# A change to a kernel

A Trainium2 kernel in raw Bass. Each change is traced through the code before it is run; then its result is given, and at the end why.

## The inputs

The reference program's inputs, by name, type and shape:

~~~text
L0_attn_normalized_resid_pre: float32 [16, 512, 128]
L0_attn_Qs: float32 [16, 128, 64]
L0_attn_Qbs: float32 [16, 64]
L0_attn_Ks: float32 [16, 128, 64]
L0_attn_Kbs: float32 [16, 64]
L0_attn_Vs: float32 [16, 128, 64]
L0_attn_Vbs: float32 [16, 64]
L0_attn_O: float32 [16, 64, 128]
L0_attn_Ob: float32 [128]
L0_ffn_w_gate: float32 [352, 128]
L0_ffn_w_up: float32 [352, 128]
L0_ffn_w_down: float32 [128, 352]
~~~

## The kernel

This version passes the check below. Parts that the changes do not touch are left out, as marked.

~~~python
import concourse.bass as bass
from concourse import mybir
from contextlib import ExitStack
def preln_block_kernel(nc, x, wq, bq, wk, bk, wv, bv, wo, bo, w_gate, w_up, w_down, out):
    f32, f32r, i32 = mybir.dt.float32, mybir.dt.float32r, mybir.dt.int32
    bf16 = mybir.dt.bfloat16
    ALU, ACT, AX = mybir.AluOpType, mybir.ActivationFunctionType, mybir.AxisListType
    NB, SEQ, D = x.shape
    NH, _, DH = wq.shape
    NI = w_gate.shape[0]
    P = 128
    NT = SEQ // P
    NPAIR = NH // 2
    HEADS, PAIRS, GROUPS, TILES = NB * NH, NB * NPAIR, NB * NH // 4, NB * NT
    ICH = [(a, min(P, NI - a)) for a in range(0, NI, P)]
    BLK = 16
    XBLK, HBLK = D // BLK, NI // BLK
    EPS, MASKED = 1e-5, -1e30
    ROUND = 1.5 * 2 ** 22
    SHRINK = 1 - 2.0 ** -22
    EXPONENT = 0x7F800000
    S_CHUNKS = [[(3, 0, 512)], [(2, 0, 384), (0, 384, 128)], [(1, 0, 256)]]
    T_CHUNKS = [[(0, 0, 512)], [(1, 0, 384), (3, 384, 128)], [(2, 0, 256)]]
    CHUNK_AT, CHUNK_LEN = [0, 512, 1024], [512, 512, 256]
    P_AT = {j: CHUNK_AT[c] + o for c, ch in enumerate(T_CHUNKS) for j, o, _ in ch}
    PLEN = sum(CHUNK_LEN)
    FIN, OPROJ, ZT, PV, SCORE, MAXT, MAXS, PROJ = 22, 23, 24, 25, 26, 30, 31, 33
    VPROJ, XT, XNORM, XSTAT, LOAD = 34, 35, 36, 37, 39
    FSTAT, FSCALE, FQUANT, FUP, FH1, FH2, FTR, FDOWN = 7, 6, 5, 4, 3, 2, 1, 0
    PERIOD = 2 * NH
    TURNS = NB // 2 - 1
    xv = x.rearrange("b (j p) d -> b p j d", p=P)
    ov = out.rearrange("b (j p) d -> (b j) p d", p=P)
    ctx = ExitStack()
    with ctx:
        def sb(name, shape, dt=f32):
            return ctx.enter_context(nc.sbuf_tensor(name, shape, dt))
        def sem(name):
            return ctx.enter_context(nc.semaphore(name))
        wq_in = sb("wq_in", [P, NH, DH])
        wk_in = sb("wk_in", [P, NH, DH])
        wv_in = sb("wv_in", [P, NH, DH])
        bq_row = sb("bq_row", [1, NH * DH])
        bk_row = sb("bk_row", [1, NH * DH])
        bv_row = sb("bv_row", [1, NH * DH])
        wo_sb = sb("wo_sb", [P, NPAIR, D])
        bo_col = sb("bo_col", [P, 1])
        wg_in = sb("wg_in", [P, len(ICH), D])
        wu_in = sb("wu_in", [P, len(ICH), D])
        wd_in = sb("wd_in", [P, NI])
        ident = sb("ident", [P, P])
        diff = sb("diff", [P, P])
        unit0 = sb("unit0", [1, P])
        mask = sb("mask", [P, SEQ], bf16)
        half_pow = sb("half_pow", [P, NT])
        qa = sb("qa", [P, P])
        ka = sb("ka", [P, P])
        a_hi = sb("a_hi", [P, NH, P], f32r)
        a_lo = sb("a_lo", [P, NH, P], f32r)
        va_hi = sb("va_hi", [P, NH * DH], f32r)
        va_lo = sb("va_lo", [P, NH * DH], f32r)
        wgT = sb("wgT", [P, NI])
        wuT = sb("wuT", [P, NI])
        wdT = sb("wdT", [P, len(ICH), D])
        x_in = sb("x_in", [P, 2, NT, D])
        xstat = sb("xstat", [P, NT, 6])
        xmv = sb("xmv", [P, NT, 2])
        xvar = sb("xvar", [P, NT])
        xrstd = sb("xrstd", [P, NT])
# ... lines 70 to 73 left out
        q_lo = sb("q_lo", [P, 8, SEQ], f32r)
        v1 = sb("v1", [P, 2, NT, NH, DH + 1])
        rowmax = sb("rowmax", [P, 2, 4 * NT])
        negmax = sb("negmax", [4 * NT, 2, P], f32r)
# ... lines 78 to 90 left out
        xqT = sb("xqT", [P, P])
        th = sb("th", [P, NI])
        ha = sb("ha", [P, NI])
        hh = sb("hh", [P, NI])
        hq = sb("hq", [P, NI])
        hqT = sb("hqT", [P, len(ICH), P])
        y_out = sb("y_out", [P, 2, D])
        q_max = sb("q_max", [P, HBLK])
        q_scale = sb("q_scale", [P, HBLK])
        q_rec = sb("q_rec", [P, HBLK])
        q_y = sb("q_y", [P, NI])
        q_e = sb("q_e", [P, NI])
        bank = [ctx.enter_context(nc.psum_tensor(f"bank{i}", [P, 512], f32)) for i in range(8)]
        s_bank, t_bank = bank[0:2], bank[2:4]
        aux, zb, acc = bank[4:6], bank[6], bank[7]
        passed = sem("passed")
        ld_w, ld_f = sem("ld_w"), sem("ld_f")
        consts_set, diff_set = sem("consts_set"), sem("diff_set")
        dve_set = sem("dve_set")
        prep_pe, prep_act, prep_dve = sem("prep_pe"), sem("prep_act"), sem("prep_dve")
        wquant = sem("wquant")
        x_loaded, x_stats, x_rstd, x_normed = sem("x_loaded"), sem("x_stats"), sem("x_rstd"), sem("x_normed")
        xt_done, xhi_done, xlo_done = sem("xt_done"), sem("xhi_done"), sem("xlo_done")
        v_done, v_taken = sem("v_done"), sem("v_taken")
        proj_done, qhi_done, qlo_done = sem("proj_done"), sem("qhi_done"), sem("qlo_done")
        s_done = [sem(f"s_done{c}") for c in range(3)]
        s_maxed = [sem(f"s_maxed{c}") for c in range(3)]
        maxt_done, neg_done, neg_placed = sem("maxt_done"), sem("neg_done"), sem("neg_placed")
        t_done = [sem(f"t_done{c}") for c in range(3)]
        exp_done = [sem(f"exp_done{c}") for c in range(3)]
        masked, pv_done, z_normed = sem("masked"), sem("pv_done"), sem("z_normed")
        zt_done, zt_taken, o_done, attn_taken = sem("zt_done"), sem("zt_taken"), sem("o_done"), sem("attn_taken")
        fin_done, x1_done = sem("fin_done"), sem("x1_done")
        f_stats, f_rstd, f_quant = sem("f_stats"), sem("f_rstd"), sem("f_quant")
        xqt_done, xqt_taken = sem("xqt_done"), sem("xqt_taken")
        gate_done, tanh_done, gate_taken = sem("gate_done"), sem("tanh_done"), sem("gate_taken")
        up_done, h_done, hquant = sem("up_done"), sem("h_done"), sem("hquant")
        ht_done, ht_taken, down_done, y_done = sem("ht_done"), sem("ht_taken"), sem("down_done"), sem("y_done")
        stored = [sem("stored0"), sem("stored1")]
        class Slot:
            def __init__(self, t, turn=None):
                self.t, self.turn = t, turn
            def due(self, lead, limit, every=1, phase=0):
                n = self.t + lead - phase
                if n % every:
                    return None
                k = n // every
                if self.turn is None and not 0 <= k < limit:
                    return None
                return k
            def n(self, k, every=1, each=1):
                if self.turn is None:
                    return each * k
                return self.turn * (each * PERIOD // every) + each * k
        def wait(eng, s, sm, k, every=1, each=1):
            if s.turn is None:
                if k > 0:
                    eng.wait_ge(sm, each * k)
            else:
                assert k > 0
                eng.wait_ge(sm, s.n(k, every, each))
        def wait_alone(eng, s, sm, k, every=1, each=1):
            wait(eng, s, sm, k, every, each)
            eng.sem_inc(passed, 1)
        def walk(eng, do):
            for t in range(-LOAD, 0):
                do(Slot(t))
            with eng.Fori(0, TURNS) as turn:
                for t in range(PERIOD):
                    do(Slot(t, turn))
            for t in range(TURNS * PERIOD, HEADS):
                do(Slot(t))
        def aux_users(s):
            users = []
            def add(kind, k, sm, every=1):
                if k is not None:
                    users.append((kind, k, sm, every))
            add("fin", s.due(FIN, NB, NH, NH - 1), x1_done, NH)
            add("xqT", s.due(FUP, TILES, 4), xqt_taken, 4)
            add("hqT", s.due(FTR, TILES, 4), ht_taken, 4)
            add("down", s.due(FDOWN, TILES, 4), y_done, 4)
            add("maxT", s.due(MAXT, GROUPS, 4, 3), neg_done, 4)
            add("xT", s.due(XT, NB, NH), xlo_done, NH)
            vc = s.due(VPROJ, NB * NH)
            if vc is not None and vc % NH < 2 * NT:
                add("v", vc // NH * 2 * NT + vc % NH, v_taken, 2)
            add("proj", s.due(PROJ, HEADS), qlo_done, 1)
            add("gate", s.due(FUP, TILES, 4), gate_taken, 4)
            add("up", s.due(FUP, TILES, 4), h_done, 4)
            add("zT", s.due(ZT, PAIRS, 2, 1), zt_taken, 2)
            return users
        aux_at, in_turn = {}, 0
# ... lines 183 to 189 left out
        assert in_turn % 2 == 0
        def aux_of(s, kind):
            return aux[aux_at[s.t, kind] % 2]
        def wait_aux_free(s, kind):
            at = aux_at[s.t, kind]
            if at < 2:
                return
            t, (_, k, sm, every) = users_seen[at - 2]
            if s.turn is None and 0 <= t < PERIOD:
                k += (TURNS - 1) * PERIOD // every
            wait(nc.tensor, s, sm, k + 1, every)
        block = ctx.enter_context(nc.Block())
        @block.sync
        def _(sp):
            sp.sem_inc(stored[0], 16)
            sp.sem_inc(stored[1], 16)
            for dst, src in ((wq_in, wq), (wk_in, wk), (wv_in, wv)):
                sp.dma_start(dst[:, :, :], src.rearrange("h d k -> d h k")).then_inc(ld_w, 16)
            for dst, src in ((bq_row, bq), (bk_row, bk), (bv_row, bv)):
                sp.dma_start(dst[:, :], src.rearrange("(o h) k -> o (h k)", o=1)).then_inc(ld_w, 16)
            sp.dma_start(wo_sb[:, :, :], wo.rearrange("(p a) k d -> (a k) p d", a=2)).then_inc(ld_w, 16)
            sp.dma_start(bo_col[:, :], bo.rearrange("(d o) -> d o", o=1)).then_inc(ld_w, 16)
            for dst, src in ((wg_in, w_gate), (wu_in, w_up)):
                for c, (a, m) in enumerate(ICH):
                    sp.dma_start(dst[0:m, c, :], src[a:a + m, :]).then_inc(ld_f, 16)
            sp.dma_start(wd_in[:, :], w_down).then_inc(ld_f, 16)
            def do(s):
                b = s.due(LOAD, NB, NH)
                if b is not None:
                    src = xv[b] if s.turn is None else xv[s.n(b, NH) & (NB - 1)]
                    wait_alone(sp, s, x1_done, b - 1, NH)
                    sp.dma_start(x_in[:, b % 2, :, :], src).then_inc(x_loaded, 16)
                g = s.due(MAXT, GROUPS, 4, 3)
                if g is not None:
                    wait_alone(sp, s, neg_done, g + 1, 4)
                    wait(sp, s, qlo_done, 4 * g + 4, 1)
                    at = 4 * (g % 2)
                    sp.dma_start(q_lo[0:1, at:at + 4, :].bitcast(f32),
                                 negmax[:, g % 2, :].bitcast(f32)).then_inc(neg_placed, 16)
                f = s.due(FDOWN, TILES, 4)
                if f is not None:
                    dst = ov[f] if s.turn is None else ov[s.n(f, 4)]
                    wait_alone(sp, s, y_done, f + 1, 4)
                    sp.dma_start(dst, y_out[:, f % 2, :]).then_inc(stored[f % 2], 16)
            walk(sp, do)
            sp.wait_ge(stored[0], 16 * (TILES // 2 + 1))
            sp.wait_ge(stored[1], 16 * (TILES // 2 + 1))
        @block.gpsimd
        def _(pool):
            nc.gpsimd.memset(ident[:, :], 1.0)
            nc.gpsimd.memset(half_pow[:, :], -0.5)
            nc.gpsimd.memset(unit0[:, :], 0.0)
            nc.gpsimd.memset(mask[:, :], 0.0)
            pool.drain()
            nc.gpsimd.memset(unit0[0:1, 0:1], 1.0)
            nc.gpsimd.affine_select(ident[:, :], ident[:, :], pattern=[[-1, P]], compare_op=ALU.is_equal,
                                    fill=0.0, base=0, channel_multiplier=1)
            nc.gpsimd.affine_select(mask[:, SEQ - P:SEQ], mask[:, SEQ - P:SEQ], pattern=[[-1, P]],
                                    compare_op=ALU.is_ge, fill=MASKED, base=0, channel_multiplier=1)
            pool.drain()
            nc.gpsimd.tensor_copy(diff[:, :], ident[:, :])
            pool.drain()
            nc.gpsimd.memset(diff[0:1, :], -1.0)
            pool.drain()
            nc.gpsimd.memset(diff[:, 0:1], 0.0)
            pool.drain()
            pool.sem_inc(consts_set, 1)
            def do(s):
                h = s.due(SCORE, HEADS)
                b = s.due(XSTAT, NB, NH)
                f = s.due(FSTAT, TILES, 4)
                if b is not None:
                    wait_alone(pool, s, x_stats, b + 1, NH)
                    nc.gpsimd.tensor_scalar(xvar[:, :], xmv[:, :, 1], EPS, None, ALU.add)
                    pool.drain()
                    nc.gpsimd.tensor_tensor(xrstd[:, :], xvar[:, :], half_pow[:, :], ALU.pow).then_inc(x_rstd, 1)
                if f is not None:
                    wait_alone(pool, s, f_stats, f + 1, 4)
                    nc.gpsimd.tensor_scalar(fvar[:, :], fmv[:, 1:2], EPS, None, ALU.add)
                    pool.drain()
                    nc.gpsimd.tensor_tensor(frstd[:, :], fvar[:, :], half_pow[:, 0:1], ALU.pow).then_inc(f_rstd, 1)
                if h is not None:
                    for c, chunk in enumerate(T_CHUNKS):
                        wait_alone(pool, s, exp_done[c], h + 1)
                        for j, _, _ in chunk:
                            blk = probs[:, h % 2, P_AT[j]:P_AT[j] + P]
                            last = nc.gpsimd.affine_select(blk, blk, pattern=[[1, P]], compare_op=ALU.is_ge,
                                                           fill=0.0, base=0, channel_multiplier=-1)
                    last.then_inc(masked, 1)
            walk(pool, do)
        @block.scalar
        def _(act):
            for p in range(NPAIR):
                act.wait_ge(prep_pe, 2 * p + 1)
                nc.scalar.activation(qa[:, :], s_bank[0][:, 0:P], ACT.Copy, scale=DH ** -0.5).then_inc(prep_act, 1)
                act.wait_ge(prep_pe, 2 * p + 2)
                nc.scalar.activation(a_hi[:, 2 * p, :], t_bank[0][:, 0:P], ACT.Copy)
                nc.scalar.activation(a_hi[:, 2 * p + 1, :], t_bank[1][:, 0:P], ACT.Copy).then_inc(prep_act, 1)
            for n in range(2):
                act.wait_ge(prep_pe, 2 * NPAIR + n + 1)
                nc.scalar.activation(va_hi[:, 512 * n:512 * n + 512], s_bank[n][:, :],
                                     ACT.Copy).then_inc(prep_act, 1)
            act.wait_ge(prep_pe, 2 * NPAIR + 3)
            nc.scalar.activation(wgT[:, :], t_bank[0][:, 0:NI], ACT.Copy)
            nc.scalar.activation(wuT[:, :], t_bank[1][:, 0:NI], ACT.Copy)
            for c, (a, m) in enumerate(ICH):
                last = nc.scalar.activation(wdT[0:m, c, :], acc[0:m, P * c:P * c + P], ACT.Copy)
            last.then_inc(prep_act, 1)
            def do(s):
                fd, ft = s.due(FUP, TILES, 4), s.due(FTR, TILES, 4)
                h = s.due(SCORE, HEADS)
                def exp(c):
                    if h is None:
                        return
                    wait(act, s, t_done[c], h + 1)
                    if c == 0:
                        wait(act, s, pv_done, h - 1)
                    at, m = CHUNK_AT[c], CHUNK_LEN[c]
                    nc.scalar.activation(probs[:, h % 2, at:at + m], t_bank[(3 * h + c) % 2][:, 0:m],
                                         ACT.Exp).then_inc(exp_done[c], 1)
                b = s.due(OPROJ, NB, NH, NH - 1)
                if fd is not None:
                    wait(act, s, xqt_done, fd + 1, 4)
                    wait(act, s, up_done, fd, 4)
                    nc.scalar.activation(xqT[:, :], aux_of(s, "xqT")[:, 0:P], ACT.Copy).then_inc(xqt_taken, 1)
                if ft is not None:
                    wait(act, s, ht_done, ft + 1, 4)
                    wait(act, s, down_done, ft, 4)
                    nc.scalar.activation(hqT[:, 0:2, :], aux_of(s, "hqT")[:, 0:2 * P], ACT.Copy)
                    m = ICH[2][1]
                    nc.scalar.activation(hqT[0:m, 2, :], aux_of(s, "hqT")[0:m, 2 * P:3 * P], ACT.Copy).then_inc(ht_taken, 1)
                exp(0)
                g = s.due(MAXT, GROUPS, 4, 3)
                if g is not None:
                    wait(act, s, maxt_done, g + 1, 4)
                    wait(act, s, neg_placed, g - 1, 4, 16)
                    nc.scalar.activation(negmax[:, g % 2, :], aux_of(s, "maxT")[0:4 * NT, 0:P], ACT.Copy,
                                         scale=-1.0).then_inc(neg_done, 1)
                xb = s.due(XT, NB, NH)
                if xb is not None:
                    wait(act, s, xt_done, xb + 1, NH)
                    wait(act, s, t_done[2], NH * (xb - 1))
                    nc.scalar.activation(x_hi[:, xb % 2, :], aux_of(s, "xT")[:, :], ACT.Copy).then_inc(xhi_done, 1)
                vc = s.due(VPROJ, NB * NH)
                if vc is not None and vc % NH < 2 * NT:
                    vb, c = vc // NH, vc % NH
                    wait(act, s, v_done, 2 * NT * vb + c + 1, 2)
                    if c == 0:
                        wait(act, s, pv_done, NH * (vb - 1))
                    j, n = c // 2, c % 2
                    nc.scalar.activation(v1[:, vb % 2, j, NH // 2 * n:NH // 2 * (n + 1), 0:DH],
                                         aux_of(s, "v")[:, :].rearrange("p (h k) -> p h k", k=DH),
                                         ACT.Copy).then_inc(v_taken, 1)
                hp = s.due(PROJ, HEADS)
                if hp is not None:
                    wait(act, s, proj_done, hp + 1)
                    wait(act, s, t_done[2], hp - 7)
                    nc.scalar.activation(q_hi[:, hp % 8, :], aux_of(s, "proj")[:, :], ACT.Copy).then_inc(qhi_done, 1)
                exp(1)
                if fd is not None:
                    wait(act, s, gate_done, fd + 1, 4)
                    wait(act, s, gate_taken, fd, 4)
                    nc.scalar.activation(th[:, :], aux_of(s, "gate")[:, 0:NI], ACT.Tanh, scale=0.5).then_inc(tanh_done, 1)
                exp(2)
                p = s.due(ZT, PAIRS, 2, 1)
                if p is not None:
                    wait(act, s, zt_done, p + 1, 2)
                    wait(act, s, o_done, p - 1, 2)
                    nc.scalar.activation(zT[:, p % 2, :], aux_of(s, "zT")[:, :], ACT.Copy).then_inc(zt_taken, 1)
                if b is not None:
                    wait(act, s, o_done, NPAIR * (b + 1), 2)
                    wait(act, s, fin_done, b, NH)
                    nc.scalar.activation(attnT[:, :], acc[:, :], ACT.Identity,
                                         bias=bo_col[:, 0:1]).then_inc(attn_taken, 1)
            walk(act, do)
        @block.vector
        def _(dve):
            def blocks(ap):
                return ap.rearrange("p (n k) -> p n k", k=BLK)
            def over_block(ap, m, nb):
                return ap.rearrange("p (n o) -> p n o", o=1).to_broadcast([m, nb, BLK])
            def fp4_scale(src, m, nb):
                nc.vector.tensor_reduce(q_max[0:m, 0:nb], blocks(src), AX.X, ALU.max, apply_absolute_value=True)
                dve.drain()
                nc.vector.tensor_scalar(q_scale[0:m, 0:nb], q_max[0:m, 0:nb], 1.0 / 6.0, 1e-12, ALU.mult, ALU.max)
                dve.drain()
                nc.vector.reciprocal(q_rec[0:m, 0:nb], q_scale[0:m, 0:nb])
                dve.drain()
            def fp4_units(src, m, nb):
                n = nb * BLK
                y, e = q_y[0:m, 0:n], q_e[0:m, 0:n]
                nc.vector.scalar_tensor_tensor(blocks(y), blocks(src), SHRINK,
                                               over_block(q_rec[0:m, 0:nb], m, nb), ALU.mult, ALU.mult)
                dve.drain()
                nc.vector.tensor_scalar(e.bitcast(i32), y.bitcast(i32), EXPONENT, None, ALU.bitwise_and)
                dve.drain()
                nc.vector.tensor_scalar(e, e, 1.0, None, ALU.max)
                dve.drain()
            def fp4_round(dst, m, nb):
                n = nb * BLK
                y, e = q_y[0:m, 0:n], q_e[0:m, 0:n]
                nc.vector.scalar_tensor_tensor(y, e, ROUND, y, ALU.mult, ALU.add)
                dve.drain()
                nc.vector.scalar_tensor_tensor(y, e, -ROUND, y, ALU.mult, ALU.add)
                dve.drain()
                return nc.vector.tensor_tensor(blocks(dst), blocks(y), over_block(q_scale[0:m, 0:nb], m, nb),
                                               ALU.mult)
            nc.vector.memset(xn[:, :, 0:1], 1.0)
            nc.vector.memset(v1[:, 0, :, :, DH:DH + 1], 1.0)
            nc.vector.memset(v1[:, 1, :, :, DH:DH + 1], 1.0).then_inc(dve_set, 1)
            dve.wait_ge(ld_f, 16 * (2 * len(ICH) + 1))
            for w in (wg_in, wu_in):
                for c, (a, m) in enumerate(ICH):
                    fp4_scale(w[0:m, c, :], m, XBLK)
                    fp4_units(w[0:m, c, :], m, XBLK)
                    fp4_round(w[0:m, c, :], m, XBLK)
                    dve.drain()
            fp4_scale(wd_in[:, :], P, HBLK)
            fp4_units(wd_in[:, :], P, HBLK)
            fp4_round(wd_in[:, :], P, HBLK).then_inc(wquant, 1)
            for p in range(NPAIR):
                dve.wait_ge(prep_pe, 2 * p + 1)
                dve.wait_ge(prep_act, 2 * p + 1)
                nc.vector.tensor_copy(ka[:, :], s_bank[0][:, P:2 * P]).then_inc(prep_dve, 1)
                dve.wait_ge(prep_act, 2 * p + 2)
                for a in range(2):
                    last = nc.vector.tensor_tensor(a_lo[:, 2 * p + a, :], t_bank[a][:, 0:P],
                                                   a_hi[:, 2 * p + a, :].bitcast(f32), ALU.subtract)
                last.then_inc(prep_dve, 1)
            for n in range(2):
                dve.wait_ge(prep_act, 2 * NPAIR + n + 1)
                nc.vector.tensor_tensor(va_lo[:, 512 * n:512 * n + 512], s_bank[n][:, :],
                                        va_hi[:, 512 * n:512 * n + 512].bitcast(f32),
                                        ALU.subtract).then_inc(prep_dve, 1)
            def do(s):
                h = s.due(MAXS, HEADS)
                def row_max(c):
                    if h is None:
                        return
                    g = h // 4
                    if c == 0 and h % 4 == 0:
                        wait(dve, s, maxt_done, g - 1, 4)
                    wait_alone(dve, s, s_done[c], h + 1)
                    for i, at, m in S_CHUNKS[c]:
                        col = NT * (h % 4) + i
                        last = nc.vector.tensor_tensor_reduce(
                            out=junk[:, h % 2, i, 0:m], in0=s_bank[(3 * h + c) % 2][:, at:at + m],
                            in1=mask[:, SEQ - m:SEQ], scale=1.0, scalar=-3e38, op0=ALU.add, op1=ALU.max,
                            accum_out=rowmax[:, g % 2, col:col + 1])
                    last.then_inc(s_maxed[c], 1)
# ... lines 440 to 453 left out
                if b is not None:
                    wait(dve, s, fin_done, b + 1, NH)
                    nc.vector.tensor_tensor(x1[:, b % 2, :, :], aux_of(s, "fin")[:, :].rearrange("p (j d) -> p j d", d=D),
                                            x_in[:, b % 2, :, :], ALU.add).then_inc(x1_done, 1)
                f = s.due(FDOWN, TILES, 4)
                if f is not None:
                    wait(dve, s, down_done, f + 1, 4)
                    wait(dve, s, stored[f % 2], f // 2 + 1, 8, 16)
                    nc.vector.tensor_tensor(y_out[:, f % 2, :], aux_of(s, "down")[:, 0:D], x1[:, f // NT % 2, f % NT, :],
                                            ALU.add).then_inc(y_done, 1)
                row_max(1)
                fq, f1, f2 = s.due(FQUANT, TILES, 4), s.due(FH1, TILES, 4), s.due(FH2, TILES, 4)
# ... lines 466 to 470 left out
                if f2 is not None:
                    wait(dve, s, ht_done, f2, 4)
                    fp4_round(hq[:, :], P, HBLK).then_inc(hquant, 1)
                hp = s.due(PROJ, HEADS)
                if hp is not None:
                    wait(dve, s, qhi_done, hp + 1)
                    nc.vector.tensor_tensor(q_lo[:, hp % 8, :], aux_of(s, "proj")[:, :], q_hi[:, hp % 8, :].bitcast(f32),
                                            ALU.subtract).then_inc(qlo_done, 1)
                b = s.due(XT, NB, NH)
                if b is not None:
                    wait(dve, s, xhi_done, b + 1, NH)
                    nc.vector.tensor_tensor(x_lo[:, b % 2, :], aux_of(s, "xT")[:, :], x_hi[:, b % 2, :].bitcast(f32),
                                            ALU.subtract).then_inc(xlo_done, 1)
                row_max(2)
                f = s.due(FUP, TILES, 4)
# ... lines 486 to 511 left out
                if fs is not None:
                    wait(dve, s, f_rstd, fs + 1, 4)
                    nc.vector.tensor_scalar(fn[:, :], x1[:, fs // NT % 2, fs % NT, :], fmv[:, 0:1], frstd[:, 0:1],
                                            ALU.subtract, ALU.mult)
                    dve.drain()
                    fp4_scale(fn[:, :], P, XBLK)
                if fq is not None:
                    wait(dve, s, xqt_done, fq, 4)
                    fp4_round(xq[:, :], P, XBLK).then_inc(f_quant, 1)
                if f1 is not None:
                    fp4_units(hh[:, :], P, HBLK)
                f = s.due(FSTAT, TILES, 4)
                if f is not None:
                    if f % NT == 0:
                        wait(dve, s, x1_done, f // NT + 1, NH)
                    nc.vector.bn_stats(fstat[:, :], x1[:, f // NT % 2, f % NT, :])
                    dve.drain()
                    nc.vector.bn_aggr(fmv[:, :], fstat[:, :]).then_inc(f_stats, 1)
            walk(dve, do)
        @block.tensor
        def _(pe):
            def split3(dst, st, mv, first=True):
                nc.tensor.matmul(dst, st[0], mv[0], start=True, stop=False)
                nc.tensor.matmul(dst, st[0], mv[1], start=False, stop=False)
                return nc.tensor.matmul(dst, st[1], mv[0], start=False, stop=True)
            pe.wait_ge(ld_w, 16 * 8)
            pe.wait_ge(consts_set, 1)
            for p in range(NPAIR):
                if p:
                    pe.wait_ge(prep_dve, 2 * p - 1)
                for w, row, at in ((wq_in, bq_row, 0), (wk_in, bk_row, P)):
                    nc.tensor.matmul(s_bank[0][:, at:at + P], w[:, 2 * p:2 * p + 2, :], diff[:, :],
                                     start=True, stop=False)
                    last = nc.tensor.matmul(s_bank[0][:, at:at + P], row[0:1, P * p:P * p + P], unit0[0:1, :],
                                            start=False, stop=True)
                last.then_inc(prep_pe, 1)
                pe.wait_ge(prep_dve, 2 * p + 1)
                for a in range(2):
                    last = nc.tensor.matmul(t_bank[a][:, 0:P], qa[DH * a:DH * a + DH, :],
                                            ka[DH * a:DH * a + DH, :], start=True, stop=True)
                last.then_inc(prep_pe, 1)
            for n in range(2):
                nc.tensor.matmul(s_bank[n][:, :], diff[:, :], wv_in[:, NH // 2 * n:NH // 2 * (n + 1), :],
                                 start=True, stop=False)
                nc.tensor.matmul(s_bank[n][:, :], unit0[0:1, :], bv_row[0:1, 512 * n:512 * n + 512],
                                 start=False, stop=True).then_inc(prep_pe, 1)
            pe.wait_ge(prep_dve, 2 * NPAIR)
            pe.wait_ge(wquant, 1)
            for w, dst in ((wg_in, t_bank[0]), (wu_in, t_bank[1])):
                for c, (a, m) in enumerate(ICH):
                    nc.tensor.transpose(dst[:, a:a + m], w[0:m, c, :], ident[0:m, 0:m])
            for c, (a, m) in enumerate(ICH):
                last = nc.tensor.transpose(acc[0:m, P * c:P * c + P], wd_in[:, a:a + m], ident[:, :])
            last.then_inc(prep_pe, 1)
            pe.wait_ge(prep_act, 2 * NPAIR + 3)
            pe.wait_ge(prep_dve, 2 * NPAIR + 2)
            pe.wait_ge(dve_set, 1)
            def do(s):
                hs, ht, hp, hv = (s.due(n, HEADS) for n in (MAXS, SCORE, PROJ, PV))
                def max_scores(c):
                    if hs is None:
                        return
                    b = hs // NH % 2
                    if c == 0:
                        wait(pe, s, qhi_done, hs + 1)
                        wait(pe, s, s_maxed[1], hs)
                    if c == 1:
                        wait(pe, s, s_maxed[2], hs)
                    if c == 2:
                        wait(pe, s, s_maxed[0], hs + 1)
                    for i, at, m in S_CHUNKS[c]:
                        last = nc.tensor.matmul(s_bank[(3 * hs + c) % 2][:, at:at + m],
                                                q_hi[:, hs % 8, P * i:P * i + P], x_hi[:, b, 0:m],
                                                start=True, stop=True)
                    last.then_inc(s_done[c], 1)
# ... lines 587 to 604 left out
                def values(tiles):
# ... lines 606 to 610 left out
                        wait(pe, s, z_normed, hv)
                        if hv % NH == 0:
                            wait(pe, s, v_taken, 2 * NT * (hv // NH + 1), 2)
                    for i in tiles:
                        for j in range(i + 1):
                            at = P_AT[j] + P * (i - j)
                            last = nc.tensor.matmul(zb[:, (DH + 1) * i:(DH + 1) * (i + 1)],
                                                    probs[:, hv % 2, at:at + P], v1[:, b, j, hv % NH, :],
                                                    start=(j == 0), stop=(j == i))
                    if tiles[-1] == NT - 1:
                        last.then_inc(pv_done, 1)
                fd, ft, fy = s.due(FUP, TILES, 4), s.due(FTR, TILES, 4), s.due(FDOWN, TILES, 4)
                max_scores(0)
                b = s.due(FIN, NB, NH, NH - 1)
                if b is not None:
                    wait(pe, s, attn_taken, b + 1, NH)
                    wait_aux_free(s, "fin")
                    for j in range(NT):
                        last = nc.tensor.transpose(aux_of(s, "fin")[:, P * j:P * j + P], attnT[:, P * j:P * j + P], ident[:, :])
                    last.then_inc(fin_done, 1)
                scores(0)
                if fd is not None:
                    wait(pe, s, f_quant, fd + 1, 4)
                    wait_aux_free(s, "xqT")
                    nc.tensor.transpose(aux_of(s, "xqT")[:, 0:P], xq[:, :], ident[:, :]).then_inc(xqt_done, 1)
                if ft is not None:
                    wait(pe, s, hquant, ft + 1, 4)
                    wait_aux_free(s, "hqT")
                    for c, (a, m) in enumerate(ICH):
                        last = nc.tensor.transpose(aux_of(s, "hqT")[0:m, P * c:P * c + P], hq[:, a:a + m], ident[:, :])
                    last.then_inc(ht_done, 1)
                if fy is not None:
# ... lines 643 to 650 left out
                if g is not None:
                    wait(pe, s, s_maxed[1], 4 * g + 4)
                    wait(pe, s, s_maxed[2], 4 * g + 4)
                    wait_aux_free(s, "maxT")
                    nc.tensor.transpose(aux_of(s, "maxT")[0:4 * NT, 0:P], rowmax[:, g % 2, :], ident[:, :]).then_inc(maxt_done, 1)
                b = s.due(XT, NB, NH)
                if b is not None:
# ... lines 658 to 680 left out
                if fd is not None:
                    wait(pe, s, xqt_taken, fd + 1, 4)
                    wait_aux_free(s, "gate")
                    nc.tensor.matmul(aux_of(s, "gate")[:, 0:NI], xqT[:, :], wgT[:, :], start=True, stop=True).then_inc(gate_done, 1)
                values([0, 1, 2])
                if fd is not None:
                    wait_aux_free(s, "up")
                    nc.tensor.matmul(aux_of(s, "up")[:, 0:NI], xqT[:, :], wuT[:, :], start=True, stop=True).then_inc(up_done, 1)
                scores(2)
                values([3])
# ... lines 691 to 698 left out
                if p is not None:
                    wait(pe, s, zt_taken, p + 1, 2)
                    if p % NPAIR == 0:
                        wait(pe, s, attn_taken, p // NPAIR, NH)
                    nc.tensor.matmul(acc[:, :], wo_sb[:, p % NPAIR, :], zT[:, p % 2, :], start=(p % NPAIR == 0),
                                     stop=(p % NPAIR == NPAIR - 1)).then_inc(o_done, 1)
            walk(pe, do)
_INS = ['L0_attn_normalized_resid_pre', 'L0_attn_Qs', 'L0_attn_Qbs', 'L0_attn_Ks', 'L0_attn_Kbs', 'L0_attn_Vs',
        'L0_attn_Vbs', 'L0_attn_O', 'L0_attn_Ob', 'L0_ffn_w_gate', 'L0_ffn_w_up', 'L0_ffn_w_down']
def kernel(**inputs):
# ... lines 709 to 714 left out
    for name in _INS:
        a = _np.ascontiguousarray(inputs[name])
        arrays[f"in_{name}"] = a
        args.append(nc.dram_tensor(f"in_{name}", a.shape, _mybir.dt.from_np(a.dtype), kind="ExternalInput").ap())
    shape = inputs[_INS[0]].shape
    args.append(nc.dram_tensor("out_x", shape, _mybir.dt.float32, kind="ExternalOutput").ap())
# ... lines 721 to 723 left out
~~~

## The check

Each version is built for the chip and then run in the instruction-level simulator with its race detector on. The run must end, and the outputs must be finite and agree with the reference within bounds. A version can fail by a data race, a semaphore race, a deadlock, NaN or inf, wrong values, a read of memory that it has not written, or a refusal by the build. The simulator fills memory that was never written with NaN and refuses most reads of bytes that still belong to an earlier tile.

## Change 1, to the kernel above

~~~diff
--- before.py
+++ after.py
@@ -27,6 +27,7 @@
     FIN, OPROJ, ZT, PV, SCORE, MAXT, MAXS, PROJ = 22, 23, 24, 25, 26, 30, 31, 33
     VPROJ, XT, XNORM, XSTAT, LOAD = 34, 35, 36, 37, 39
     FSTAT, FSCALE, FQUANT, FUP, FH1, FH2, FTR, FDOWN = 7, 6, 5, 4, 3, 2, 1, 0
+    WQUANT, WT = -16, -8
     PERIOD = 2 * NH
     TURNS = NB // 2 - 1
     xv = x.rearrange("b (j p) d -> b p j d", p=P)
@@ -53,8 +54,8 @@
         unit0 = sb("unit0", [1, P])
         mask = sb("mask", [P, SEQ], bf16)
         half_pow = sb("half_pow", [P, NT])
-        qa = sb("qa", [P, P])
-        ka = sb("ka", [P, P])
+        qa = sb("qa", [P, 2, P])
+        ka = sb("ka", [P, 2, P])
         a_hi = sb("a_hi", [P, NH, P], f32r)
         a_lo = sb("a_lo", [P, NH, P], f32r)
         va_hi = sb("va_hi", [P, NH * DH], f32r)
@@ -107,8 +108,10 @@
         ld_w, ld_f = sem("ld_w"), sem("ld_f")
         consts_set, diff_set = sem("consts_set"), sem("diff_set")
         dve_set = sem("dve_set")
-        prep_pe, prep_act, prep_dve = sem("prep_pe"), sem("prep_act"), sem("prep_dve")
-        wquant = sem("wquant")
+        qk_done, qa_set, ka_set = sem("qk_done"), sem("qa_set"), sem("ka_set")
+        am_done, ahi_set, alo_set = sem("am_done"), sem("ahi_set"), sem("alo_set")
+        vw_done, vahi_set, valo_set = sem("vw_done"), sem("vahi_set"), sem("valo_set")
+        wquant, wt_done, wt_taken = sem("wquant"), sem("wt_done"), sem("wt_taken")
         x_loaded, x_stats, x_rstd, x_normed = sem("x_loaded"), sem("x_stats"), sem("x_rstd"), sem("x_normed")
         xt_done, xhi_done, xlo_done = sem("xt_done"), sem("xhi_done"), sem("xlo_done")
         v_done, v_taken = sem("v_done"), sem("v_taken")
@@ -165,6 +168,9 @@
             def add(kind, k, sm, every=1):
                 if k is not None:
                     users.append((kind, k, sm, every))
+            if s.t == WT:
+                for n, kind in enumerate(("wg", "wu", "wd")):
+                    add(kind, n, wt_taken)
             add("fin", s.due(FIN, NB, NH, NH - 1), x1_done, NH)
             add("xqT", s.due(FUP, TILES, 4), xqt_taken, 4)
             add("hqT", s.due(FTR, TILES, 4), ht_taken, 4)
@@ -279,22 +285,22 @@
             walk(pool, do)
         @block.scalar
         def _(act):
-            for p in range(NPAIR):
-                act.wait_ge(prep_pe, 2 * p + 1)
-                nc.scalar.activation(qa[:, :], s_bank[0][:, 0:P], ACT.Copy, scale=DH ** -0.5).then_inc(prep_act, 1)
-                act.wait_ge(prep_pe, 2 * p + 2)
-                nc.scalar.activation(a_hi[:, 2 * p, :], t_bank[0][:, 0:P], ACT.Copy)
-                nc.scalar.activation(a_hi[:, 2 * p + 1, :], t_bank[1][:, 0:P], ACT.Copy).then_inc(prep_act, 1)
+            for p in range(NPAIR + 1):
+                if p < NPAIR:
+                    act.wait_ge(qk_done, p + 1)
+                    if p >= 2:
+                        act.wait_ge(am_done, p - 1)
+                    nc.scalar.activation(qa[:, p % 2, :], s_bank[p % 2][:, 0:P], ACT.Copy,
+                                         scale=DH ** -0.5).then_inc(qa_set, 1)
+                if p >= 1:
+                    act.wait_ge(am_done, p)
+                    nc.scalar.activation(a_hi[:, 2 * p - 2:2 * p, :],
+                                         t_bank[(p - 1) % 2][:, 0:2 * P].rearrange("p (h f) -> p h f", f=P),
+                                         ACT.Copy).then_inc(ahi_set, 1)
             for n in range(2):
-                act.wait_ge(prep_pe, 2 * NPAIR + n + 1)
+                act.wait_ge(vw_done, n + 1)
                 nc.scalar.activation(va_hi[:, 512 * n:512 * n + 512], s_bank[n][:, :],
-                                     ACT.Copy).then_inc(prep_act, 1)
-            act.wait_ge(prep_pe, 2 * NPAIR + 3)
-            nc.scalar.activation(wgT[:, :], t_bank[0][:, 0:NI], ACT.Copy)
-            nc.scalar.activation(wuT[:, :], t_bank[1][:, 0:NI], ACT.Copy)
-            for c, (a, m) in enumerate(ICH):
-                last = nc.scalar.activation(wdT[0:m, c, :], acc[0:m, P * c:P * c + P], ACT.Copy)
-            last.then_inc(prep_act, 1)
+                                     ACT.Copy).then_inc(vahi_set, 1)
             def do(s):
                 fd, ft = s.due(FUP, TILES, 4), s.due(FTR, TILES, 4)
                 h = s.due(SCORE, HEADS)
@@ -307,6 +313,14 @@
                     at, m = CHUNK_AT[c], CHUNK_LEN[c]
                     nc.scalar.activation(probs[:, h % 2, at:at + m], t_bank[(3 * h + c) % 2][:, 0:m],
                                          ACT.Exp).then_inc(exp_done[c], 1)
+                if s.t == WT:
+                    for n, (kind, dst) in enumerate((("wg", wgT), ("wu", wuT))):
+                        act.wait_ge(wt_done, n + 1)
+                        nc.scalar.activation(dst[:, :], aux_of(s, kind)[:, 0:NI], ACT.Copy).then_inc(wt_taken, 1)
+                    act.wait_ge(wt_done, 3)
+                    for c, (a, m) in enumerate(ICH):
+                        last = nc.scalar.activation(wdT[0:m, c, :], aux_of(s, "wd")[0:m, P * c:P * c + P], ACT.Copy)
+                    last.then_inc(wt_taken, 1)
                 b = s.due(OPROJ, NB, NH, NH - 1)
                 if fd is not None:
                     wait(act, s, xqt_done, fd + 1, 4)
@@ -397,31 +411,33 @@
             nc.vector.memset(xn[:, :, 0:1], 1.0)
             nc.vector.memset(v1[:, 0, :, :, DH:DH + 1], 1.0)
             nc.vector.memset(v1[:, 1, :, :, DH:DH + 1], 1.0).then_inc(dve_set, 1)
-            dve.wait_ge(ld_f, 16 * (2 * len(ICH) + 1))
-            for w in (wg_in, wu_in):
-                for c, (a, m) in enumerate(ICH):
-                    fp4_scale(w[0:m, c, :], m, XBLK)
-                    fp4_units(w[0:m, c, :], m, XBLK)
-                    fp4_round(w[0:m, c, :], m, XBLK)
-                    dve.drain()
-            fp4_scale(wd_in[:, :], P, HBLK)
-            fp4_units(wd_in[:, :], P, HBLK)
-            fp4_round(wd_in[:, :], P, HBLK).then_inc(wquant, 1)
-            for p in range(NPAIR):
-                dve.wait_ge(prep_pe, 2 * p + 1)
-                dve.wait_ge(prep_act, 2 * p + 1)
-                nc.vector.tensor_copy(ka[:, :], s_bank[0][:, P:2 * P]).then_inc(prep_dve, 1)
-                dve.wait_ge(prep_act, 2 * p + 2)
-                for a in range(2):
-                    last = nc.vector.tensor_tensor(a_lo[:, 2 * p + a, :], t_bank[a][:, 0:P],
-                                                   a_hi[:, 2 * p + a, :].bitcast(f32), ALU.subtract)
-                last.then_inc(prep_dve, 1)
+            for p in range(NPAIR + 1):
+                if p < NPAIR:
+                    dve.wait_ge(qk_done, p + 1)
+                    if p >= 2:
+                        dve.wait_ge(am_done, p - 1)
+                    nc.vector.tensor_copy(ka[:, p % 2, :], s_bank[p % 2][:, P:2 * P]).then_inc(ka_set, 1)
+                if p >= 1:
+                    dve.wait_ge(ahi_set, p)
+                    nc.vector.tensor_tensor(a_lo[:, 2 * p - 2:2 * p, :],
+                                            t_bank[(p - 1) % 2][:, 0:2 * P].rearrange("p (h f) -> p h f", f=P),
+                                            a_hi[:, 2 * p - 2:2 * p, :].bitcast(f32),
+                                            ALU.subtract).then_inc(alo_set, 1)
             for n in range(2):
-                dve.wait_ge(prep_act, 2 * NPAIR + n + 1)
+                dve.wait_ge(vahi_set, n + 1)
                 nc.vector.tensor_tensor(va_lo[:, 512 * n:512 * n + 512], s_bank[n][:, :],
                                         va_hi[:, 512 * n:512 * n + 512].bitcast(f32),
-                                        ALU.subtract).then_inc(prep_dve, 1)
+                                        ALU.subtract).then_inc(valo_set, 1)
+            pieces = [(m, w[0:m, c, :], XBLK) for w in (wg_in, wu_in) for c, (a, m) in enumerate(ICH)]
+            pieces.append((P, wd_in[:, :], HBLK))
             def do(s):
+                if s.turn is None and 0 <= s.t - WQUANT < len(pieces):
+                    m, w, nb = pieces[s.t - WQUANT]
+                    dve.wait_ge(ld_f, 16 * len(pieces))
+                    dve.drain()
+                    fp4_scale(w, m, nb)
+                    fp4_units(w, m, nb)
+                    fp4_round(w, m, nb).then_inc(wquant, 1)
                 h = s.due(MAXS, HEADS)
                 def row_max(c):
                     if h is None:
@@ -536,35 +552,34 @@
                 return nc.tensor.matmul(dst, st[1], mv[0], start=False, stop=True)
             pe.wait_ge(ld_w, 16 * 8)
             pe.wait_ge(consts_set, 1)
-            for p in range(NPAIR):
-                if p:
-                    pe.wait_ge(prep_dve, 2 * p - 1)
-                for w, row, at in ((wq_in, bq_row, 0), (wk_in, bk_row, P)):
-                    nc.tensor.matmul(s_bank[0][:, at:at + P], w[:, 2 * p:2 * p + 2, :], diff[:, :],
-                                     start=True, stop=False)
-                    last = nc.tensor.matmul(s_bank[0][:, at:at + P], row[0:1, P * p:P * p + P], unit0[0:1, :],
-                                            start=False, stop=True)
-                last.then_inc(prep_pe, 1)
-                pe.wait_ge(prep_dve, 2 * p + 1)
-                for a in range(2):
-                    last = nc.tensor.matmul(t_bank[a][:, 0:P], qa[DH * a:DH * a + DH, :],
-                                            ka[DH * a:DH * a + DH, :], start=True, stop=True)
-                last.then_inc(prep_pe, 1)
+            for p in range(NPAIR + 1):
+                if p < NPAIR:
+                    if p >= 2:
+                        pe.wait_ge(qa_set, p - 1)
+                        pe.wait_ge(ka_set, p - 1)
+                    for w, row, at in ((wq_in, bq_row, 0), (wk_in, bk_row, P)):
+                        nc.tensor.matmul(s_bank[p % 2][:, at:at + P], w[:, 2 * p:2 * p + 2, :], diff[:, :],
+                                         start=True, stop=False)
+                        last = nc.tensor.matmul(s_bank[p % 2][:, at:at + P], row[0:1, P * p:P * p + P],
+                                                unit0[0:1, :], start=False, stop=True)
+                    last.then_inc(qk_done, 1)
+                if p >= 1:
+                    pe.wait_ge(qa_set, p)
+                    pe.wait_ge(ka_set, p)
+                    if p >= 3:
+                        pe.wait_ge(alo_set, p - 2)
+                    for a in range(2):
+                        last = nc.tensor.matmul(t_bank[(p - 1) % 2][:, P * a:P * a + P],
+                                                qa[DH * a:DH * a + DH, (p - 1) % 2, :],
+                                                ka[DH * a:DH * a + DH, (p - 1) % 2, :], start=True, stop=True)
+                    last.then_inc(am_done, 1)
             for n in range(2):
                 nc.tensor.matmul(s_bank[n][:, :], diff[:, :], wv_in[:, NH // 2 * n:NH // 2 * (n + 1), :],
                                  start=True, stop=False)
                 nc.tensor.matmul(s_bank[n][:, :], unit0[0:1, :], bv_row[0:1, 512 * n:512 * n + 512],
-                                 start=False, stop=True).then_inc(prep_pe, 1)
-            pe.wait_ge(prep_dve, 2 * NPAIR)
-            pe.wait_ge(wquant, 1)
-            for w, dst in ((wg_in, t_bank[0]), (wu_in, t_bank[1])):
-                for c, (a, m) in enumerate(ICH):
-                    nc.tensor.transpose(dst[:, a:a + m], w[0:m, c, :], ident[0:m, 0:m])
-            for c, (a, m) in enumerate(ICH):
-                last = nc.tensor.transpose(acc[0:m, P * c:P * c + P], wd_in[:, a:a + m], ident[:, :])
-            last.then_inc(prep_pe, 1)
-            pe.wait_ge(prep_act, 2 * NPAIR + 3)
-            pe.wait_ge(prep_dve, 2 * NPAIR + 2)
+                                 start=False, stop=True).then_inc(vw_done, 1)
+            pe.wait_ge(alo_set, NPAIR)
+            pe.wait_ge(valo_set, 2)
             pe.wait_ge(dve_set, 1)
             def do(s):
                 hs, ht, hp, hv = (s.due(n, HEADS) for n in (MAXS, SCORE, PROJ, PV))
@@ -620,6 +635,18 @@
                     if tiles[-1] == NT - 1:
                         last.then_inc(pv_done, 1)
                 fd, ft, fy = s.due(FUP, TILES, 4), s.due(FTR, TILES, 4), s.due(FDOWN, TILES, 4)
+                if s.t == WT:
+                    pe.wait_ge(wquant, 2 * len(ICH) + 1)
+                    for kind, w in (("wg", wg_in), ("wu", wu_in)):
+                        wait_aux_free(s, kind)
+                        for c, (a, m) in enumerate(ICH):
+                            last = nc.tensor.transpose(aux_of(s, kind)[:, a:a + m], w[0:m, c, :], ident[0:m, 0:m])
+                        last.then_inc(wt_done, 1)
+                    wait_aux_free(s, "wd")
+                    for c, (a, m) in enumerate(ICH):
+                        last = nc.tensor.transpose(aux_of(s, "wd")[0:m, P * c:P * c + P], wd_in[:, a:a + m],
+                                                   ident[:, :])
+                    last.then_inc(wt_done, 1)
                 max_scores(0)
                 b = s.due(FIN, NB, NH, NH - 1)
                 if b is not None:
~~~

### Trace

1. Hunks in order.
 - `WQUANT, WT = -16, -8`: new slot times.
 - `qa`, `ka` become `[P, 2, P]`, two slots each.
 - `prep_*` is split into `qk_done`, `qa_set`, `ka_set`, `am_done`, `ahi_set`, `alo_set`, `vw_done`, `vahi_set`, `valo_set`, plus `wt_done`, `wt_taken`.
 - `aux_users`: wg, wu, wd at `s.t == WT`.
 - Scalar prep: pipelined qa and a_hi copies; the weight transposes' copies move into `do`.
 - Vector prep: pipelined ka and a_lo; weight quantization moves into `do` as `pieces`.
 - Tensor prep: pair p in `s_bank[p % 2]`, both products of pair p-1 in `t_bank[(p-1) % 2]`.
 - Tensor `do`: transposes into aux banks at WT.

2. Sizes. 512-column V chunks and `NH // 2` heads of DH give DH = 64, NH = 16, NPAIR = 8, with SEQ = 512, NT = 4. ICH has three chunks, so `pieces` has 7 entries. qa and ka grow by 512 bytes per partition each, which is small. 256 fp32 columns in a t_bank are 1 KiB, inside one 2 KiB bank.

3. Slot reuse in tensor prep. p=0 writes `s_bank[0]`, p=1 writes `s_bank[1]`, then the products of pair 0 after `qa_set` 1 and `ka_set` 1. p=2 rewrites `s_bank[0]` after counts 1, when pair 0 was copied. At p=3 pair 2 rewrites `t_bank[0]` after `alo_set` 1, which is pair 0's subtraction. At p=8 the waits are `qa_set` 8, `ka_set` 8, `alo_set` 6, then pair 7 goes to `t_bank[1]`, whose pair 5 is finished. The V chunks then find both s_banks free. Addresses are reused safely.

4. qa and ka slots. At p=2 Scalar and Vector wait `am_done` 1, so pair 0's products have read slot 0. At p=7 they wait 6, pair 5 done. No cycle: PE at p=2 needs only counts 1, which follow from `qk_done` 1. Those counts close.

5. Are the two readers of `s_bank[p % 2]` apart in time? Scalar: `act.wait_ge(qk_done, p + 1)` then reads `s_bank[p % 2][:, 0:P]`. Vector: `dve.wait_ge(qk_done, p + 1)` then reads `s_bank[p % 2][:, P:2 * P]`. The old code had `dve.wait_ge(prep_act, 2 * p + 1)` before the ka copy, holding it behind the qa copy; that wait is gone.
 At p=0 both wait for `qk_done` 1 and nothing else. At p=3 both wait `qk_done` 4 and `am_done` 2. At p=7 both wait 8 and 6. In between Vector waits `ahi_set`, which names pair p-1 and not Scalar's current qa copy. In program order Scalar issues qa copy p before a_hi of pair p-1, but Vector's wait for `ahi_set` p comes after its ka copy p and orders nothing for it.
 The columns are disjoint, but the bank and all four quadrants are the same. The Trainium skill's PSUM page says that ScalarE and VectorE accesses to one bank and quadrant at the same time collide, reads against reads and disjoint columns included. Nothing orders this pair on any of the eight trips, and at p=0 Vector has only short memsets ahead while PE waits for eight loads, so both start on the same increment. This is an unordered bank conflict.

6. The two products. `qa[DH * a:DH * a + DH, ...]` puts a=0 on rows 0 to 63 and a=1 on rows 64 to 127. Before, they wrote `t_bank[0]` and `t_bank[1]`. Now both write `t_bank[(p - 1) % 2]`, columns 0:128 and 128:256, all 128 partitions, with no wait between. The tensor engine page has different row groups run concurrently, and the PSUM page says two TensorE writes from different row tiles of one tiling mode into one bank and quadrant raise the collision. A second conflict of the same kind, at p=1 to 8. The second product's `start=True` clears only bits of a finished group, so no value is lost by that.

7. a_hi against a_lo. Vector waits `ahi_set` p before reading the t_bank that Scalar read, so that pair is ordered. The V chunks are ordered by `vahi_set`. PE closes with `alo_set` 8 and `valo_set` 2 before the walk.

8. Quantization. `pieces` run at t = -16 to -10, once each, since turn is None there and the walk begins at -39. Each begins with a drain and `ld_f` at 112, which equals 7 transfers of 16. `wquant` reaches 7 at t=-10; PE waits 7 at t=-8. The shared q_ buffers are next used at t=-6 (FSCALE), four slots later. Vector's pieces wait on no PE work of t=-8, so there is no cycle.

9. Transposes in aux. At t=-8 the three users come first in `aux_users` and first among PE's aux uses, matching order. wd takes wg's bank and waits `wt_taken` 1; Scalar supplies it after `wt_done` 1. PROJ is due (25) and takes wu's bank after `wt_taken` 2. Lines 183 to 189, which build `aux_at`, are left out. `wgT` is first read at t=-4 after `xqt_taken` 1, an increment on a later ScalarE activation; that queue is strict FIFO by the skill, so the wgT copies precede it. `wdT` is read later, after `ht_taken`. The lines of the down product are left out.

10. Weighing. Counts, slots and the moved weight work close. What remains is the loss of the Vector wait on Scalar's copy, met at p=0, and then row tiles 0 and 64 sharing a bank at p=1. Both are bank conflicts with nothing ordering them; the first comes at the start of the run. Values would be right if the conflict went unchecked, which leaves some room for a pass. The forecast is a data race through a PSUM bank conflict.

Verdict before the run: it fails with a data race (chance of passing: 20 in 100).

### Result

The version failed with a data race.

~~~text
PsumBankConflict: PSUM bank conflict (core 0): Activation READ(bank0) and the earlier DVE READ(bank0) both use PSUM bank 0, partitions 0-31, and nothing orders them: the earlier instruction is DVE instruction #4 and engine Activation is only synchronized with DVE instructions through #0.
Prior Instruction I-2451 : DVE TensorCopy wait:S[qk_done]>=1 out=[dt.float32@ka_set:[[256, 128], [1, 128]]] in=[dt.float32@bank0_set+128:[[512, 128], [1, 128]]]  update:S[ka_set]++1
Current Instruction I-1170 : ACT Activation wait:S[qk_done]>=1 out=[dt.float32@qa_set:[[256, 128], [1, 128]]] in=[dt.float32@bank0_set:[[512, 128], [1, 128]], 0, 0.125, 0] func=ActivationFunctionType.Copy  update:S[qa_set]++1
~~~

## Trying a fix

Step 5 found this: the ACT `qa` copy (I-1170) and the DVE `ka` copy (I-2451) wait only for `qk_done` 1 and read bank 0, partitions 0-31. The `ka` copy needs `qa_set` `p + 1`. Step 6's products share a bank likewise and need a completion wait between them.

~~~diff
--- before.py
+++ after.py
@@ -111,4 +111,5 @@
         qk_done, qa_set, ka_set = sem("qk_done"), sem("qa_set"), sem("ka_set")
         am_done, ahi_set, alo_set = sem("am_done"), sem("ahi_set"), sem("alo_set")
+        am_half = sem("am_half")
         vw_done, vahi_set, valo_set = sem("vw_done"), sem("vahi_set"), sem("valo_set")
         wquant, wt_done, wt_taken = sem("wquant"), sem("wt_done"), sem("wt_taken")
@@ -417,4 +418,5 @@
                     if p >= 2:
                         dve.wait_ge(am_done, p - 1)
+                    dve.wait_ge(qa_set, p + 1)
                     nc.vector.tensor_copy(ka[:, p % 2, :], s_bank[p % 2][:, P:2 * P]).then_inc(ka_set, 1)
                 if p >= 1:
@@ -570,7 +572,11 @@
                         pe.wait_ge(alo_set, p - 2)
                     for a in range(2):
+                        if a == 1:
+                            pe.wait_ge(am_half, p)
                         last = nc.tensor.matmul(t_bank[(p - 1) % 2][:, P * a:P * a + P],
                                                 qa[DH * a:DH * a + DH, (p - 1) % 2, :],
                                                 ka[DH * a:DH * a + DH, (p - 1) % 2, :], start=True, stop=True)
+                        if a == 0:
+                            last.then_inc(am_half, 1)
                     last.then_inc(am_done, 1)
             for n in range(2):
~~~

Each `ka` copy now follows the `qa` copy from the same bank, and `am_half` reaches `p` before the second product starts. No cycle appears: `qa` copy `p` needs only `qk_done` `p + 1`, `am_done` `p - 1` and earlier ScalarE work, none of it needing `ka` copy `p`. One semaphore is added. The remaining risk is a fault in the moved weight work, whose bank assignment rests partly on left-out lines; its printed counts close, so a pass is likely. Chance of passing: 86 in 100.

The patched version passed the check.

The pass confirms that the reported conflict is gone and that no other fault stops this check; the patched version was not run on a chip. The patch cures the reported fault. No run tested the `am_half` hunk alone, so its need rests on the documented rule. The patch gives up the overlap of the `qa` and `ka` copies and of the two row-tile products. `dve.wait_ge(qk_done, p + 1)` is now redundant.

## Why change 1 failed

The deciding rule is on the Trainium skill's PSUM page: two engines may not access one bank and quadrant at once, reads against reads and disjoint columns included. Before the change `dve.wait_ge(prep_act, 2 * p + 1)` protected the two copies. `qa_set` at `p + 1` takes its place, since it rises when the Scalar read completes.

A chip would be harmed when the reads overlap: the page measured that pairing raising `PSUM_COLLISION`, with readers mostly getting wrong data.

The trace in hindsight. Step 5 decided it. Step 4 is incomplete where it says that PE at p=2 needs only counts 1: that holds for the refill of `s_bank[0]`, while the products of pair 1 in the same trip wait for `qa_set` 2 and `ka_set` 2. Those follow from `qk_done` 2, given at p=1, so there is still no cycle. Step 10 says that values would be right if the conflict went unchecked; on a chip that does not hold where the reads overlap.

The failing run settles step 5 only. It did not report step 6's second fault, the products of row tiles 0 and 64 in one `t_bank`. The patched version has the wait on `am_half` between them, so its pass does not show whether the check would have refused them. The PSUM page alone supports that harm.

Step 9 rests partly on left-out lines, for `aux_at` and the down product. Its `wgT` order has firmer support than FIFO, likely, as far as the bank order rests on those lines: the PROJ user at t=-8 waits `wt_taken` 2, before PE reads `wgT` at t=-4.

To carry over. When a setup loop is pipelined and its shared semaphores are split, check for each PSUM bank and quadrant that any two engines that access it are still ordered with each other, two readers included and not merely reader and writer, even on disjoint columns. Check also that matmuls from different row tiles of one tiling mode keep separate banks or quadrants, or have a completion wait or an explicit drain between them.
